# A change to a kernel

A Trainium2 kernel in raw Bass. Each change is traced through the code before it is run; then its result is given, and at the end why.

## The inputs

From the reference program:

~~~python
kernel_name = 'mk_flamingo_gated_d4_seqx_r4_3bc28d'
~~~

The reference program's inputs, by name, type and shape:

~~~text
x: float32 [16, 112, 256]
ctx_1024: float32 [16, 375, 256]
mask_Bx1xSxS2_ik1: int32 [16, 1, 112, 375]
mask_BxSxS2_ff0: float32 [16, 112, 375]
g_xattn: float32 [4]
g_ffn: float32 [4]
L0_xattn_wq: float32 [256, 256]
L0_xattn_wk: float32 [256, 256]
L0_xattn_wv: float32 [256, 256]
L0_xattn_wo: float32 [256, 256]
L0_xattn_bo: float32 [256]
L0_ffn_gate_w: float32 [8, 256]
L0_ffn_gate_b: float32 [8]
L0_ffn_expert_w: float32 [8, 256, 256]
L0_ffn_expert_b: float32 [8, 256]
L1_xattn_wq: float32 [256, 256]
L1_xattn_wk: float32 [256, 256]
L1_xattn_wv: float32 [256, 256]
L1_xattn_wo: float32 [256, 256]
L1_xattn_bq: float32 [256]
L1_xattn_bk: float32 [256]
L1_xattn_bv: float32 [256]
L1_xattn_bo: float32 [256]
L1_ffn_gate_w: float32 [8, 256]
L1_ffn_gate_b: float32 [8]
L1_ffn_expert_w: float32 [8, 256, 256]
L1_ffn_expert_b: float32 [8, 256]
L2_xattn_wq: float32 [256, 256]
L2_xattn_bq: float32 [256]
L2_xattn_wk: float32 [256, 256]
L2_xattn_bk: float32 [256]
L2_xattn_wv: float32 [256, 256]
L2_xattn_bv: float32 [256]
L2_xattn_wo: float32 [256, 256]
L2_xattn_bo: float32 [256]
L2_ffn_w1: float32 [8, 256, 1024]
L2_ffn_b1: float32 [8, 1024]
L2_ffn_w2: float32 [8, 1024, 256]
L2_ffn_b2: float32 [8, 256]
L3_xattn_Wq: float32 [256, 256]
L3_xattn_Wk: float32 [256, 256]
L3_xattn_Wv: float32 [256, 256]
L3_ffn_w_gate: float32 [704, 256]
L3_ffn_w_up: float32 [704, 256]
L3_ffn_w_down: float32 [256, 704]
~~~

## The kernel

This version passes the check below. Parts that the changes do not touch are left out, as marked.

~~~python
from contextlib import ExitStack
import concourse.bass as bass
from concourse import mybir
from concourse.alu_op_type import AluOpType as ALU
ACT = mybir.ActivationFunctionType
F32 = mybir.dt.float32
F16 = mybir.dt.float16
BF16 = mybir.dt.bfloat16
I32 = mybir.dt.int32
U32 = mybir.dt.uint32
AX_X = mybir.AxisListType.X
B = 16
S = 112
SK = 375
D = 256
KC = D // 128
H = 16
HD = D // H
KT = 3
KR = SK // KT
HG = 4
# ... lines 22 to 24 left out
N3 = 704
QB = 16
WR = 88
WT = N3 // WR
# ... lines 29 to 35 stand in the diff
BK_MISC, BK_PV, BK_KV, BK_S, BK_ST = 0, 1, 2, 4, 6
class Shared:
    pass
class Steps:
    def __init__(self, eng, sem):
        self.eng, self.sem, self.n, self.base = eng, sem, 0, 0
# ... lines 42 to 45 left out
    def sync(self):
        self.eng.wait_ge(self.sem, self.base + self.n)
# ... lines 48 to 53 left out
        self.base = 0
        self.n = start + trips * per_trip
def at_least(eng, sem, value):
    if isinstance(value, int) and value <= 0:
        return
    assert isinstance(value, int) or value.min_val > 0
    eng.wait_ge(sem, value)
def carry(eng, g):
    if eng is g.dve:
        eng.memset(g.scratch_dve[0:1, 0:1], 0.0)
    else:
        eng.tensor_tensor(g.scratch[0:1, 2:3], g.scratch[0:1, 3:4], g.scratch[0:1, 4:5], ALU.mult)
def held(eng, g, sem, value):
    if not isinstance(value, int) or value > 0:
        eng.wait_ge(g.s_ready, 1)
        at_least(eng, sem, value)
class Turn:
    def __init__(self, t, u, **on):
        self.t, self.u, self.i, self.on = t, u, t * 2 + u, on
    def half(self, k):
        return self.t + (self.u + k) // 2
def build(nc, a, out):
    ctx = ExitStack()
    with ctx:
        def sb(name, shape, dt, where=ctx):
            return where.enter_context(nc.sbuf_tensor(name, shape, dt))
        def sem(name):
            return ctx.enter_context(nc.semaphore(name))
        ps = ctx.enter_context(nc.psum_tensor("ps", [128, 8, 512], F32))
        g = Shared()
        g.ps = ps
# ... lines 85 to 95 left out
        g.ctxT = sb("ctxT", [128, 2, KC, B * SK], F16)
        g.fw = [sb(f"fw{i}", [128, 4096], F32) for i in range(2)]
        g.xn = [sb(f"xn{i}", [S, D], F32) for i in range(2)]
        g.xnT = [sb(f"xnT{i}", [128, KC, S], F32) for i in range(2)]
# ... lines 100 to 105 stand in the diff
        g.stage_number = 0
        run_stage(nc, g, prepare, nc, a, g)
        attn = ExitStack()
        with attn:
# ... lines 110 to 126 left out
        def sem(name):
            count[0] += 1
            return names.enter_context(nc.semaphore(name, num=used[count[0] - 1]))
        g.sem = sem
# ... lines 131 to 136 left out
def prepare(nc, a, g):
    s_in, s_x, s_mem, s_tanh, s_dve = (g.sem(n) for n in ("s_in", "s_x", "s_mem", "s_tanh", "s_dve0"))
    with nc.Block() as block:
        @block.sync
        def _(sp):
            clear_stale(sp, g)
            sp.dma_start(g.gates[:, :], a["g"].partition_broadcast(128)).then_inc(s_in, 16)
            sp.dma_start(g.x[:, :, :], a["x"].rearrange("b s d -> s b d")).then_inc(s_x, 16)
        @block.gpsimd
        def _(pool):
# ... lines 147 to 149 left out
            pool.affine_select(out=g.ident[:, :], in_=g.ident[:, :], compare_op=ALU.not_equal, fill=1.0,
                               base=0, pattern=[[-1, 128]], channel_multiplier=1).then_inc(s_mem, 1)
        @block.scalar
        def _(act):
# ... lines 154 to 156 left out
        def _(dve):
            step = Steps(dve, s_dve)
            dve.wait_ge(s_x, 16)
# ... lines 160 to 164 left out
def row_stats(dve, g, step, b, updated=None, count=None):
# ... lines 166 to 194 left out
def attention_buffers(nc, g):
    sb = g.sbl
    g.wq = sb("wq", [128, KC, D], F32)
    g.wkv = sb("wkv", [128, 2, KC, D], F32)
    g.wkv_split = sb("wkv_split", [128, 2, 2, KC, D], F16)
    g.wo = sb("wo", [128, HG, D], F32)
    g.wo_flat = sb("wo_flat", [128, KC, D], F32)
    g.bvo = sb("bvo", [1, D], F32)
    g.bq = sb("bq", [128, KC], F32)
    g.bk = sb("bk", [128, KC], F32)
    g.bv = sb("bv", [128, KC], F32)
    g.stage = [sb(f"stage{i}", [128, KC, SK], F32) for i in range(2)]
    g.qf = [sb(f"qf{i}", [128, KC, S], F32) for i in range(2)]
    g.q_split = [sb(f"qs{i}", [128, 2, KC, S], F16) for i in range(2)]
# ... lines 209 to 215 stand in the diff
    g.m_row = [sb(f"m_row{i}", [S, S], F16) for i in range(2)]
# ... lines 217 to 233 stand in the diff
    clipped = layer == 1
# ... lines 235 to 242 stand in the diff
    s_bvo_in = sem("bias_row")
    s_ctx = [sem(f"ctx_loaded{i}") for i in range(2)]
    s_ctx_hi = sem("ctx_high")
    s_ctx_lo = sem("ctx_low")
    s_xn = sem("xn")
    s_t = sem("transposed")
    s_xnT = sem("xnT")
    s_q = sem("q")
# ... lines 251 to 257 stand in the diff
    s_v = sem("v")
    s_vsb = sem("v_copied")
    s_maskin = [sem(f"mask_loaded{i}") for i in range(2)]
    s_mask = sem("mask_add")
    s_s = sem("scores")
# ... lines 263 to 265 left out
    s_mrow = sem("m_row")
    s_mstack = sem("m_stacked")
    s_raw = sem("raw_scores")
    s_clip = sem("clipped")
    s_st = sem("scoresT")
    s_exp = sem("exp")
    s_pv = sem("weighed")
    s_o = sem("o")
    s_wod = sem("wo_done")
    s_x = sem("x_updated")
# ... lines 276 to 286 stand in the diff
        for i in range(-3 if first else -2, 1):
            body(Turn(i // 2, i % 2), stages(i))
        pairs = (B - 4) // 2
        full = stages(1)
        def two(t):
            body(Turn(t, 1), full)
            body(Turn(t + 1, 0), full)
        step.loop(pairs, per_trip, two)
        for i in range(1 + 2 * pairs, B + 1):
            body(Turn(i // 2, i % 2), stages(i))
    with nc.Block() as block:
        @block.sync
        def _(sp):
            clear_stale(sp, g)
            if first:
# ... lines 302 to 325 stand in the diff
                    load_experts(sp, a, g, layer)
                if on["c"] and not (isinstance(i, int) and i + 3 < 2):
                    held(sp, g, s_ctx_lo, i + 2)
                    held(sp, g, s_ctx_hi, i + 2)
# ... lines 330 to 382 stand in the diff
                    b = i + 2
                    pool.wait_ge(s_qf, b + 1)
                    at_least(pool, s_mstack, (i + 1) * HG)
                    if not (isinstance(b, int) and b < 2):
                        pool.wait_ge(s_qdram[par], 16 * (turn.half(0) + 1))
                    carry(pool, g)
                    step(pool.tensor_copy(g.q_split[par][:, 0, :, :], g.qf[par][:, :, :]))
                    step.sync()
                    pool.tensor_tensor(g.q_split[par][:, 1, :, :], g.qf[par][:, :, :], g.q_split[par][:, 0, :, :],
                                       ALU.subtract).then_inc(s_qsplit, 1)
                if on["m"]:
                    q = 1 - par
# ... lines 395 to 404 stand in the diff
            step = Steps(act, s_act)
            act.wait_ge(s_w, 16 * n_w)
            for w in range(2):
                step(act.activation(g.wkv_split[:, w, 0, :, :], g.wkv[:, w, :, :], ACT.Copy))
            if biased:
                step(act.activation(g.bq[:, :], g.bq[:, :], ACT.Copy, scale=SCALE))
# ... lines 411 to 417 stand in the diff
                if kt == 0:
                    at_least(act, s_pv, i * HG + hg - 1)
# ... lines 420 to 445 stand in the diff
                        at_least(act, s_qsplit, b - 1)
                        for m in range(KC):
# ... lines 448 to 453 stand in the diff
                        act.wait_ge(s_v, KT * (i + 1) + kt + 1)
                        if kt == 0:
                            at_least(act, s_pv, i * HG)
                        act.activation(g.v[q][:, kt, :, 0:HD],
                                       ps[0:KR, BK_KV + kt % 2, 0:D].rearrange("p (h d) -> p h d", h=H),
                                       ACT.Copy).then_inc(s_vsb, 1)
# ... lines 460 to 466 stand in the diff
            step = Steps(dve, s_dve)
            dve.wait_ge(s_w, 16 * n_w)
            dve.wait_ge(s_act, 2)
            for w in range(2):
                dve.tensor_tensor(g.wkv_split[:, w, 1, :, :], g.wkv[:, w, :, :], g.wkv_split[:, w, 0, :, :],
                                  ALU.subtract).then_inc(s_wsplit, 1)
            row_rstd(dve, g, step)
            def update(i):
                b = i - 1
                dve.wait_ge(s_wod, b + 1)
# ... lines 477 to 499 stand in the diff
                    normed(dve, g, b, par).then_inc(s_xn, 1)
                    for m in range(KC):
                        dve.wait_ge(s_khi, 2 * b + m + 1)
                        dve.scalar_tensor_tensor(out=g.k_split[par][:, 1, m, :], in0=ps[:, BK_KV + m, 0:SK],
                                                 scalar=g.bk[:, m:m + 1] if biased else 0.0,
                                                 in1=g.k_split[par][:, 0, m, :], op0=ALU.add,
                                                 op1=ALU.subtract).then_inc(s_klo, 1)
                for s in range(SLOTS):
                    if clipped and on["e"] and s < ST_SLOTS:
# ... lines 509 to 514 stand in the diff
                            if h == 0:
# ... lines 516 to 536 stand in the diff
        def _(pe):
            pe.wait_ge(s_w, 16 * n_w)
            if biased:
                for c in range(KC):
                    mm = pe.matmul(ps[0:1, BK_MISC, 0:D], g.bv[:, c:c + 1], g.wo_flat[:, c, :],
# ... lines 542 to 551 stand in the diff
                    for l, r in ((0, 0), (0, 1), (1, 0)):
                        mm = pe.matmul(out, lhs(l, c), rhs(r, c), start=(k == 0), stop=(k == 3 * KC - 1))
                        k += 1
                return mm
# ... lines 556 to 561 stand in the diff
                                   start=(hg == 0), stop=(hg == HG - 1))
                mm.then_inc(s_wod, 1)
            def keys(b, par):
                for m in range(KC):
                    if m == 0:
                        at_least(pe, s_vsb, KT * (b - 1))
                    if isinstance(b, int) and b == 1:
                        pe.wait_ge(s_klo, m + 1)
                    split_products(ps[:, BK_KV + m, 0:SK],
                                   lambda l, c: g.wkv_split[:, 0, l, c, m * 128:(m + 1) * 128],
                                   lambda r, c: g.ctxT[:, r, c, bass.ds(b * SK, SK)]).then_inc(s_k, 1)
            def values(b, kt):
                if kt < 2:
                    if isinstance(b, int):
                        pe.wait_ge(s_klo, min(2 * (b + 1) + kt + 1, 2 * B))
                    else:
                        pe.wait_ge(s_klo, 2 * b + kt + 3)
                else:
                    pe.wait_ge(s_vsb, KT * b + 1)
                if kt == 0 or kt == 1:
                    at_least(pe, s_vsb, KT * b)
                split_products(ps[0:KR, BK_KV + kt % 2, 0:D],
# ... lines 584 to 598 stand in the diff
                hg, kt = s // KT, s % KT
                idx = i * ST_SLOTS + s
                if kt == 0 and not clipped:
                    pe.wait_ge(s_mstack, i * HG + hg + 1)
                at_least(pe, s_exp, idx - 1)
                rows = 96 if clipped else S
                bank = ps[0:KR, BK_ST + s % 2, :]
                for r in range(2):
                    pr = 2 * hg + r
                    mm = pe.matmul(bank[:, 2 * r * S:2 * (r + 1) * S],
                                   g.k_stack[par][0:rows, pr, kt * KR:(kt + 1) * KR],
                                   g.q_stack[par][0:rows, 2 * pr:2 * pr + 2, :],
                                   start=(r == 0), stop=(r == 1), skip_group_check=True)
                mm.then_inc(s_raw if clipped else s_st, 1)
            def shift_and_mask(i, par, s):
                hg, kt = s // KT, s % KT
                if kt == 0:
# ... lines 616 to 624 stand in the diff
                if hg == 0:
                    pe.wait_ge(s_vsb, KT * (i + 1))
                    at_least(pe, s_o, i)
                for j in range(4):
                    for kt in range(KT):
                        mm = pe.matmul(pv[32 * j:32 * j + 32, hg * S:(hg + 1) * S], g.v[par][:, kt, 4 * hg + j, :],
                                       g.p[hg % 2][:, kt, j * S:(j + 1) * S], start=(kt == 0), stop=(kt == KT - 1))
# ... lines 632 to 646 stand in the diff
                        mm = pe.transpose(misc[:, c * S:(c + 1) * S], g.xn[par][:, c * 128:(c + 1) * 128],
# ... lines 648 to 657 stand in the diff
                        for m in range(KC):
                            for c in range(KC):
                                mm = pe.matmul(misc[:, m * S:(m + 1) * S], g.wq[:, c, m * 128:(m + 1) * 128],
# ... lines 661 to 669 left out
                if on["m"]:
                    if clipped:
                        pe.wait_ge(s_negm, i + 2)
                    else:
                        pe.wait_ge(s_max, (i + 2) * H)
                    if on["p"]:
                        pe.wait_ge(s_qf, i + 3)
                    at_least(pe, s_x, i)
                    pe.transpose(misc[0:H, 0:S], g.negm[1 - par][:, :], g.ident[0:S, 0:S]).then_inc(s_mt, 1)
# ... lines 679 to 688 left out
def there(i, end=B):
    return not isinstance(i, int) or 0 <= i < end
def load_experts(sp, a, g, layer):
    sp.dma_start(g.fw[layer][:, :].rearrange("p (c n) -> p c n", c=KC),
                 a[f"ew{layer}"].rearrange("(c p) n -> p c n", p=128)).then_inc(g.s_fw[layer], 16)
def experts_top2(nc, a, g, layer):
    ps = g.ps
    sem = lambda name: g.sem(f"e{layer}_{name}")
    s_w = sem("weights")
    s_const = sem("iota")
# ... lines 699 to 701 left out
    s_biasfree, s_e, s_efree, s_x = sem("bias_added"), sem("expert"), sem("expert_added"), sem("x_updated")
# ... lines 703 to 705 left out
    with local:
        def sb(name, shape, dt=F32):
            return local.enter_context(nc.sbuf_tensor(f"{name}_e{layer}", shape, dt))
# ... lines 709 to 728 left out
        with nc.Block() as block:
            @block.sync
            def _(sp):
                clear_stale(sp, g)
# ... lines 733 to 738 stand in the diff
                          allow_small_or_imprecise_dtypes=True).then_inc(s_const, 1)
            @block.scalar
            def _(act):
                step = Steps(act, s_dve)
                def body(turn):
                    i, par = turn.i, turn.u
                    q = 1 - par
                    if there(i + 1):
                        act.wait_ge(s_t, i + 2)
                        act.activation(g.xnT[q][:, :, :], ps[:, 0, 0:KC * S].rearrange("p (c s) -> p c s", c=KC),
                                       ACT.Copy).then_inc(s_xnT, 1)
# ... lines 750 to 753 left out
                        act.activation(wT[:, :], ps[0:E, 1, 0:S], ACT.Copy).then_inc(s_wTsb, 1)
                skewed(step, 0, -1, B - 1, 7, body)
            @block.vector
            def _(dve):
                step = Steps(dve, s_dve)
                row_rstd(dve, g, step)
                dve.wait_ge(s_w, 48)
                dve.wait_ge(s_const, 1)
                def add_bank(i, par, n):
# ... lines 763 to 765 left out
                    for k in range(2):
                        e = 2 * n + k
                        src, dst = acc[e % 2][:, :], acc[(e + 1) % 2][:, :]
                        if e == E - 1:
                            dst = g.x[:, i, :]
# ... lines 771 to 776 left out
                def body(turn):
# ... lines 778 to 795 left out
                    if there(i + 1):
# ... lines 797 to 816 left out
                        dve.tensor_scalar(w[q][:, :], w1[:, :], rden[:, 1:2], None, ALU.mult).then_inc(s_wt, 1)
# ... lines 818 to 824 left out
            def _(pe):
                pe.wait_ge(s_w, 48)
                pe.wait_ge(g.s_fw[layer], 16)
# ... lines 828 to 864 left out
    par = e.u if isinstance(e, Turn) else e % 2
# ... lines 866 to 873 left out
def experts_dense(nc, a, g):
    ps = g.ps
    sem = lambda name: g.sem(f"d_{name}")
# ... lines 877 to 879 left out
    s_xn, s_t, s_xnT, s_h, s_gelu, s_y, s_x = (sem(n) for n in ("xn", "transposed", "xnT", "h", "gelu", "y", "x"))
# ... lines 881 to 886 left out
    with local:
        def sb(name, shape, dt=F32):
            return local.enter_context(nc.sbuf_tensor(f"{name}_d", shape, dt))
# ... lines 890 to 896 left out
        with nc.Block() as block:
            @block.sync
            def _(sp):
# ... lines 900 to 913 left out
            def _(act):
                act.wait_ge(s_b, 32)
                def body(turn):
                    i, par = turn.i, turn.u
                    q = 1 - par
                    if there(i + 1, E):
                        act.wait_ge(s_t, i + 2)
                        act.activation(xnT[q][:, :, :], ps[:, 0, 0:KC * W].rearrange("p (c s) -> p c s", c=KC),
                                       ACT.Copy).then_inc(s_xnT, 1)
# ... lines 923 to 930 left out
            def _(dve):
# ... lines 932 to 934 left out
                def body(turn):
# ... lines 936 to 940 left out
                    if there(i, E):
                        for r in range(2):
# ... lines 943 to 947 left out
                            dve.scalar_tensor_tensor(out=g.x[:, b, :], in0=ps[0:S, 4 + r, 0:D], scalar=gate,
                                                     in1=acc[r][:, :], op0=ALU.mult, op1=ALU.add).then_inc(s_x, 1)
# ... lines 950 to 953 left out
            def _(pe):
                def body(turn):
# ... lines 956 to 965 left out
                    if there(i, E):
                        pe.wait_ge(s_w2[par], 16 * (turn.half(0) + 1))
# ... lines 968 to 984 left out
def attention_one_head(nc, a, g):
    ps = g.ps
    sem = lambda name: g.sem(f"s_{name}")
    s_w, s_m, s_msb = sem("weights"), sem("wq_wk"), sem("wq_wk_copied")
    s_mask = [sem(f"mask_loaded{i}") for i in range(2)]
    s_ctx = [sem(f"ctx_loaded{i}") for i in range(2)]
    s_xn, s_t, s_xnT, s_u, s_uhi, s_ulo = (sem(n) for n in ("xn", "transposed", "xnT", "u", "u_high", "u_low"))
    s_s, s_sm, s_neg, s_ex, s_p = (sem(n) for n in ("scores", "masked", "neg_max", "exp", "p"))
    s_pt, s_pT, s_c, s_cT, s_y, s_x = (sem(n) for n in ("p_turned", "pT", "p_ctx", "p_ctx_copied", "y", "x"))
    s_dve = sem("dve")
    gate = g.gates[0:S, 3:4]
    sb = g.sbl
    wqk = sb("wqk", [128, 2, KC, D], F32)
    m = sb("wq_wk", [128, KC, D], F32)
    wv = sb("wv3", [128, KC, D], F32)
# ... lines 1000 to 1010 left out
    with nc.Block() as block:
        @block.sync
        def _(sp):
# ... lines 1014 to 1028 left out
        def _(act):
# ... lines 1030 to 1057 left out
        def _(dve):
# ... lines 1059 to 1088 left out
        def _(pe):
# ... lines 1090 to 1149 left out
    step(dve.tensor_reduce(amax, src, AX_X, ALU.max, apply_absolute_value=True))
# ... lines 1151 to 1155 left out
    step(dve.scalar_tensor_tensor(out=scaled, in0=src, scalar=NUDGE, in1=wide(amax), op0=ALU.mult, op1=ALU.mult))
# ... lines 1157 to 1166 left out
def fp4_ffn(nc, a, g, out):
    ps = g.ps
    sem = lambda name: g.sem(f"f_{name}")
    s_w, s_wq, s_wt, s_wsb = sem("weights"), sem("w_rounded"), sem("w_turned"), sem("w_copied")
    s_xq, s_t, s_xqT, s_gu, s_silu, s_hm, s_hq = (sem(n) for n in (
        "x_rounded", "transposed", "xT", "gate_up", "silu", "h", "h_rounded"))
    s_ht, s_hT, s_y, s_x, s_xn, s_dve = (sem(n) for n in ("h_turned", "hT", "y", "x", "xn", "dve"))
    gate = g.gates[0:S, 7:8]
    sb = g.sbl
    HC = -(-N3 // 128)
    LAST = N3 - (HC - 1) * 128
# ... lines 1178 to 1198 left out
    with nc.Block() as block:
        @block.sync
        def _(sp):
# ... lines 1202 to 1215 left out
        def _(act):
# ... lines 1217 to 1245 left out
        def _(dve):
# ... lines 1247 to 1279 left out
        def _(pe):
            n = 0
            for w in range(2):
                pe.wait_ge(s_wq, w + 1)
                for c in range(KC):
                    at_least(pe, s_wsb, n - 1)
                    for t in range(WT):
                        bank = 2 * (n % 2) + t // 4
# ... lines 1288 to 1292 left out
            for k in range(HC):
                rows = 128 if k < HC - 1 else LAST
# ... lines 1295 to 1299 left out
            def body(turn):
# ... lines 1301 to 1308 left out
                if there(i):
                    pe.wait_ge(s_hq, i + 1)
                    at_least(pe, s_hT, i)
                    for k in range(HC):
                        rows = 128 if k < HC - 1 else LAST
# ... lines 1314 to 1371 left out
~~~

## The check

Each version is built for the chip and then run in the instruction-level simulator with its race detector on. The run must end, and the outputs must be finite and agree with the reference within bounds. A version can fail by a data race, a semaphore race, a deadlock, NaN or inf, wrong values, a read of memory that it has not written, or a refusal by the build. The simulator fills memory that was never written with NaN and refuses most reads of bytes that still belong to an earlier tile. The race detector takes semaphore waits and drains, with what follows from them, as order. Queue order serves between TensorE's matmuls and transposes, except in the row-tile case below; on another engine it does not order a compute instruction's write after an earlier compute instruction's read, whatever the distance. It also counts as data races, when nothing orders them, two engines on one PSUM bank and 32-partition quadrant, reads included; two matmuls from different row tiles of one tiling mode into one bank and quadrant; and two Pool instructions in which different Q7 cores both read or both write the same 16 partitions, the cores being counted from each operand's start partition. A wait on an engine's compute instruction covers its earlier compute instructions. Most reads of SBUF or PSUM bytes last written under another tensor's name are refused, padding included.

## Change 1, to the kernel above

~~~diff
--- before.py
+++ after.py
@@ -29,7 +29,8 @@
 EPS = 1e-5
 SEM_SET = 60
 SCALE = HD ** -0.5
-FAR = -1e30
+FAR = -60000.0
+M_ROW = 96
 CLIP = 100.0
 MAGIC = 0.75 * 2.0 ** 23
 NUDGE = 1.0 - 2.0 ** -22
@@ -100,6 +101,9 @@
         g.dram_q = [nc.dram_tensor(f"q_split{i}", (2, D, S), F16, kind="Internal").ap() for i in range(2)]
         g.s_out = sem("s_out")
         g.s_ready = sem("s_ready")
+        g.dram_k = [nc.dram_tensor(f"k_split{i}", (2, D, SK), F16, kind="Internal").ap() for i in range(2)]
+        g.s_aw = [sem(f"attention_weights{i}") for i in range(3)]
+        g.s_wo = [sem(f"attention_wo{i}") for i in range(3)]
         g.s_fw = [sem(f"experts_loaded{i}") for i in range(2)]
         numbers = sorted(s for s in nc.free_semaphores)
         g.sets = [range(numbers[0] + n * SEM_SET, numbers[0] + (n + 1) * SEM_SET) for n in range(2)]
@@ -209,7 +213,7 @@
     g.k_split = [sb(f"ks{i}", [128, 2, KC, SK], F16) for i in range(2)]
     g.k_stack = [sb(f"kst{i}", [S, PAIRS, SK], F16) for i in range(2)]
     g.q_stack = [sb(f"qst{i}", [S, H, S], F16) for i in range(2)]
-    g.m_stack = [sb(f"mst{i}", [S, H, S], F16) for i in range(2)]
+    g.m_stack = [sb(f"mst{i}", [128, H, S], F16) for i in range(2)]
     g.v = [sb(f"v{i}", [KR, KT, H, 32], F32) for i in range(2)]
     g.p = [sb(f"p{i}", [KR, KT, 4 * S], F32) for i in range(2)]
     g.negm = [sb(f"negm{i}", [S, H], F32) for i in range(2)]
@@ -217,17 +221,33 @@
     g.diag = sb("diag", [S, H, S], F16)
     g.sums = sb("sums", [128, 4 * S], F32)
     g.o = [sb(f"o{i}", [128, HG, S], F32) for i in range(2)]
-    g.mask_in = [sb(f"mask_in{i}", [S, SK], I32) for i in range(2)]
-    g.mask_add = [sb(f"mask_add{i}", [S, SK], BF16) for i in range(2)]
-    g.ident4 = sb("ident4", [S, 4, S], BF16)
+    g.mask_in = [sb(f"mask_in{i}", [128, SK], I32) for i in range(2)]
+    g.mask_add = [sb(f"mask_add{i}", [128, SK], F16) for i in range(2)]
+    g.mask_rows = sb("mask_rows", [128, S], F16)
+    g.far = sb("far", [128, 1], F32)
+def load_attention(sp, a, g, n):
+    for k, name in ((0, "wk"), (1, "wv")):
+        sp.dma_start(g.wkv[:, k, :, :], a[f"{name}{n}"].rearrange("(c p) o -> p c o", p=128)).then_inc(g.s_aw[n], 16)
+    sp.dma_start(g.wq[:, :, :], a[f"wq{n}"].rearrange("(c p) o -> p c o", p=128)).then_inc(g.s_aw[n], 16)
+    if n:
+        sp.dma_start(g.wo_flat[:, :, :], a[f"wo{n}"].rearrange("(c p) o -> p c o", p=128)).then_inc(g.s_aw[n], 16)
+        for t, name in ((g.bq, "bq"), (g.bk, "bk"), (g.bv, "bv")):
+            sp.dma_start(t[:, :], a[f"{name}{n}"]).then_inc(g.s_aw[n], 16)
+def load_wo(sp, a, g, n):
+    wo = a[f"wo{n}"].rearrange("(h j d) o -> j d h o", j=4, d=HD)
+    for j in range(4):
+        sp.dma_start(g.wo[32 * j:32 * j + HD, :, :], wo[j]).then_inc(g.s_wo[n], 16)
+    sp.dma_start(g.wo[HD:HD + 1, 0, :], a[f"bo{n}"].rearrange("(o n) -> o n", o=1)).then_inc(g.s_wo[n], 16)
 SLOTS = 16
-Q_SLOT = 2
+Q_SLOT = 1
 V_SLOTS = {3: 0, 5: 1, 8: 2}
+OUT_SLOT = 6
 PV_SLOTS = {4: 0, 7: 1, 10: 2, 13: 3}
-S_SLOTS = {4: [0], 5: [1], 6: [2, 3], 7: [4], 8: [5, 6], 9: [7, 8], 10: [9], 11: [10, 11], 12: [12, 13],
-           13: [14], 14: [15]}
+S_SLOTS = {2: [0], 3: [1], 4: [2], 5: [3], 6: [4, 5], 7: [6], 8: [7], 9: [8, 9], 10: [10], 11: [11],
+           12: [12, 13], 13: [14, 15]}
+FINISH_SLOT, CTX_SLOT = 0, 12
 ST_SLOTS = HG * KT
-STACK_DMAS = 12 + 6
+STACK_DMAS = 3 + 6
 def attention(nc, a, g, layer):
     ps = g.ps
     biased = layer > 0
@@ -235,8 +255,10 @@
     first = layer == 0
     n = f"{layer}"
     sem = lambda name: g.sem(f"a{n}_{name}")
-    s_w = sem("weights")
-    s_wo = sem("wo_rows")
+    s_w, s_wo = g.s_aw[layer], g.s_wo[layer]
+    s_rows = sem("mask_rows")
+    s_const = sem("constants")
+    s_far = sem("masks_zeroed")
     s_wsplit = sem("w_split")
     s_bvo = sem("bias_product")
     s_bvo_sb = sem("bias_copied")
@@ -251,7 +273,8 @@
     s_qf = sem("q_scaled")
     s_qsplit = sem("q_split")
     s_qdram = [sem(f"q_in_dram{i}") for i in range(2)]
-    s_stack = [sem(f"stacked{i}") for i in range(2)]
+    s_kdram = [sem(f"k_in_dram{i}") for i in range(2)]
+    s_stack = [[sem(f"stacked{i}_{c}") for c in range(2)] for i in range(2)]
     s_k = sem("k")
     s_khi = sem("k_high")
     s_klo = sem("k_low")
@@ -276,11 +299,12 @@
     s_dve, s_act, s_pool = sem("dve"), sem("act"), sem("pool")
     gate = g.gates[0:S, layer:layer + 1]
     m_stack = g.m_stack if clipped else g.q_stack
+    lag = 1 if clipped else 0
     mask_d = a["mask"]
     misc = ps[:, BK_MISC, :]
     pv = ps[:, BK_PV, :]
     n_w = 7 if biased else 3
-    n_constants = 14 if first else 0
+    s_read = s_raw if clipped else s_st
     def stages(i):
         return dict(e=0 <= i < B, m=0 <= i + 1 < B, p=0 <= i + 2 < B, c=first and 0 <= i + 3 < B, o=0 <= i - 1 < B)
     def schedule(step, per_trip, body):
@@ -302,24 +326,26 @@
                 for b in range(2):
                     sp.dma_start(g.stage[b][:, :, :], a["ctxT"][:, b * SK:(b + 1) * SK]
                                  .rearrange("(c p) t -> p c t", p=128)).then_inc(s_ctx[b], 16)
-            sp.dma_start(g.wkv[:, 0, :, :], a[f"wk{n}"].rearrange("(c p) o -> p c o", p=128)).then_inc(s_w, 16)
-            sp.dma_start(g.wkv[:, 1, :, :], a[f"wv{n}"].rearrange("(c p) o -> p c o", p=128)).then_inc(s_w, 16)
-            sp.dma_start(g.wq[:, :, :], a[f"wq{n}"].rearrange("(c p) o -> p c o", p=128)).then_inc(s_w, 16)
-            if biased:
-                sp.dma_start(g.wo_flat[:, :, :], a[f"wo{n}"].rearrange("(c p) o -> p c o", p=128)).then_inc(s_w, 16)
-                for t, name in ((g.bq, "bq"), (g.bk, "bk"), (g.bv, "bv")):
-                    sp.dma_start(t[:, :], a[f"{name}{n}"]).then_inc(s_w, 16)
-            held(sp, g, s_pool, 1 if first else 0)
-            wo = a[f"wo{n}"].rearrange("(h j d) o -> j d h o", j=4, d=HD)
-            for j in range(4):
-                sp.dma_start(g.wo[32 * j:32 * j + HD, :, :], wo[j]).then_inc(s_wo, 16)
-            sp.dma_start(g.wo[HD:HD + 1, 0, :], a[f"bo{n}"].rearrange("(o n) -> o n", o=1)).then_inc(s_wo, 16)
+            if first:
+                load_attention(sp, a, g, 0)
+                held(sp, g, s_pool, 1)
+                load_wo(sp, a, g, 0)
             if biased:
                 held(sp, g, s_bvo_sb, 1)
                 sp.dma_start(g.wo[HD + 1:HD + 2, 0, :], g.bvo[0:1, :]).then_inc(s_bvo_in, 16)
-            if layer < 2 and not first:
-                load_experts(sp, a, g, layer)
-            held(sp, g, s_pool, n_constants)
+            if first:
+                held(sp, g, s_const, 1)
+            def load_stack(q, c):
+                for part, half in enumerate((0, 1, 0)):
+                    src = g.dram_k[q][half, c * 128:(c + 1) * 128, :].rearrange("(r p) t -> p r t", p=32)
+                    sp.dma_start(g.k_stack[q][32 * part:32 * part + 32, 4 * c:4 * c + 4, :], src)\
+                        .then_inc(s_stack[q][c], 16)
+                for part, half in enumerate((0, 0, 1)):
+                    src = g.dram_q[q][half, c * 128:(c + 1) * 128, :].rearrange("(r e d) s -> e d r s", e=2, d=HD)
+                    for e in range(2):
+                        p0 = 32 * part + HD * e
+                        dst = g.q_stack[q][p0:p0 + HD, 8 * c:8 * c + 8, :].rearrange("p (r e) s -> p r e s", e=2)
+                        sp.dma_start(dst[:, :, e, :], src[e]).then_inc(s_stack[q][c], 16)
             def body(turn, on):
                 i, par = turn.i, turn.u
                 if first and isinstance(i, int) and i == 0:
@@ -330,53 +356,64 @@
                     b = i + 3
                     sp.dma_start(g.stage[1 - par][:, :, :], a["ctxT"][:, bass.ds(b * SK, SK)]
                                  .rearrange("(c p) t -> p c t", p=128)).then_inc(s_ctx[1 - par], 16)
-                if clipped and on["m"]:
-                    held(sp, g, s_mask, i)
-                    sp.dma_start(g.mask_in[1 - par][:, :], mask_d[i + 1, :, :]).then_inc(s_maskin[1 - par], 16)
                 if on["m"]:
-                    b, q = i + 1, 1 - par
-                    held(sp, g, s_st, (i) * ST_SLOTS)
+                    if there(i - 1):
+                        held(sp, g, s_read, i * ST_SLOTS)
+                    load_stack(1 - par, 1)
+                if on["p"]:
+                    b = i + 2
                     held(sp, g, s_khi, 2 * b + 2)
                     held(sp, g, s_klo, 2 * b + 2)
-                    for part, half in ((0, 0), (1, 1), (2, 0)):
-                        dst = g.k_stack[q][32 * part:32 * part + 32, :, :].rearrange("p (c r) t -> p c r t", c=KC)
-                        for r in range(4):
-                            sp.dma_start(dst[:, :, r, :], g.k_split[q][32 * r:32 * r + 32, half, :, :])\
-                                .then_inc(s_stack[q], 16)
-                    held(sp, g, s_qdram[q], 16 * (turn.half(1) + 1))
-                    for part, half in ((0, 0), (1, 0), (2, 1)):
-                        src = g.dram_q[q][half].rearrange("(r e d) s -> e d r s", e=2, d=HD)
-                        for e in range(2):
-                            p0 = 32 * part + HD * e
-                            dst = g.q_stack[q][p0:p0 + HD, :, :].rearrange("p (r e) s -> p r e s", e=2)
-                            sp.dma_start(dst[:, :, e, :], src[e]).then_inc(s_stack[q], 16)
-                if on["p"]:
-                    b = i + 2
+                    if there(i):
+                        held(sp, g, s_s, i * H + H // 2 + 1)
+                    sp.dma_start(g.dram_k[par].rearrange("h (c p) t -> p h c t", p=128), g.k_split[par][:, :, :, :])\
+                        .then_inc(s_kdram[par], 16)
+                    if clipped:
+                        if there(i):
+                            held(sp, g, s_mask, i + 1)
+                        for r0, p0 in ((0, 0), (M_ROW, M_ROW + H)):
+                            rows = min(S, r0 + M_ROW) - r0
+                            sp.dma_start(g.mask_in[par][p0:p0 + rows, :], mask_d[b, r0:r0 + rows, :])\
+                                .then_inc(s_maskin[par], 16)
                     held(sp, g, s_qsplit, b + 1)
-                    if there(i):
-                        held(sp, g, s_s, i * H + 1)
                     sp.dma_start(g.dram_q[par].rearrange("h (c p) s -> p h c s", p=128), g.q_split[par][:, :, :, :])\
                         .then_inc(s_qdram[par], 16)
+                    if there(i):
+                        held(sp, g, s_read, i * ST_SLOTS + ST_SLOTS // 2)
+                    held(sp, g, s_kdram[par], 16 * (turn.half(2) + 1))
+                    held(sp, g, s_qdram[par], 16 * (turn.half(2) + 1))
+                    load_stack(par, 0)
             schedule(Steps(sp, s_w), 0, body)
         @block.gpsimd
         def _(pool):
             step = Steps(pool, s_pool)
             if first:
-                memsets = [(g.wo[:, :, :], 0.0), (g.diag[0:H, :, :], 0.0), (g.ident4[:, :, :], 0.0)]
+                memsets = [(g.wo[:, :, :], 0.0), (g.mask_rows[:, :], 0.0), (g.diag[0:H, :, :], 0.0)]
                 for i in range(2):
-                    memsets += [(g.k_stack[i][96:S, :, :], 1.0), (g.q_stack[i][:, :, :], 0.0),
-                                (g.m_stack[i][:, :, :], 0.0), (g.v[i][:, :, :, HD:32], 1.0)]
+                    memsets += [(g.k_stack[i][M_ROW:S, :, :], 1.0), (g.q_stack[i][:, :, :], 0.0),
+                                (g.v[i][:, :, :, HD:32], 1.0)]
                 for constant, value in memsets:
                     step(pool.memset(constant, value))
                     step.sync()
                 step(pool.affine_select(out=g.diag[0:H, :, :], in_=g.diag[0:H, :, :], compare_op=ALU.not_equal,
                                         fill=1.0, base=0, pattern=[[-1, H], [0, S]], channel_multiplier=1))
                 step.sync()
-                step(pool.affine_select(out=g.ident4[:, :, :], in_=g.ident4[:, :, :], compare_op=ALU.not_equal,
-                                        fill=1.0, base=0, pattern=[[0, 4], [-1, S]], channel_multiplier=1))
+                step(pool.tensor_copy(g.diag[M_ROW:S, :, :], g.diag[0:H, :, :]))
                 step.sync()
-                step(pool.tensor_copy(g.diag[96:S, :, :], g.diag[0:H, :, :]))
+                pool.memset(g.far[:, :], FAR).then_inc(s_const, 1)
+                pool.wait_ge(s_const, 1)
+                for rows, base in ((slice(0, M_ROW), 0), (slice(M_ROW, 128), M_ROW - H)):
+                    step(pool.affine_select(out=g.mask_rows[rows, :], in_=g.mask_rows[rows, :],
+                                            compare_op=ALU.not_equal, fill=1.0, base=base, pattern=[[-1, S]],
+                                            channel_multiplier=1))
+                    step.sync()
+                step(pool.memset(g.mask_rows[M_ROW:S, :], 0.0))
                 step.sync()
+                pool.memset(g.far[M_ROW:S, :], 1.0).then_inc(s_rows, 1)
+                pool.wait_ge(s_rows, 1)
+                for i in range(2):
+                    step(pool.memset(g.mask_in[i][:, :], 0))
+                    step.sync()
             def body(turn, on):
                 i, par = turn.i, turn.u
                 if on["p"]:
@@ -395,10 +432,10 @@
                     pool.wait_ge(s_mrow, i + 2)
                     pool.wait_ge(s_qsplit, min(i + 3, B) if isinstance(i, int) else i + 3)
                     for hg in range(HG):
-                        pool.tensor_tensor(m_stack[q][96:S, 4 * hg:4 * hg + 4, :],
-                                           g.m_row[q][96:S, :].rearrange("p (o s) -> p o s", o=1)
+                        pool.tensor_tensor(m_stack[q][M_ROW:S, 4 * hg:4 * hg + 4, :],
+                                           g.m_row[q][M_ROW:S, :].rearrange("p (o s) -> p o s", o=1)
                                            .to_broadcast([H, 4, S]),
-                                           g.diag[96:S, 4 * hg:4 * hg + 4, :], ALU.mult).then_inc(s_mstack, 1)
+                                           g.diag[M_ROW:S, 4 * hg:4 * hg + 4, :], ALU.mult).then_inc(s_mstack, 1)
             schedule(step, 2, body)
         @block.scalar
         def _(act):
@@ -411,7 +448,12 @@
                 act.wait_ge(s_bvo, 1)
                 act.activation(g.bvo[0:1, :], ps[0:1, BK_MISC, 0:D], ACT.Copy).then_inc(s_bvo_sb, 1)
             step.sync()
-            def copy_exp(i, par, s):
+            if first:
+                act.wait_ge(s_rows, 1)
+                for i in range(2):
+                    act.activation(g.m_stack[i][:, :, :], g.mask_rows[:, :].rearrange("p (o s) -> p o s", o=1)
+                                   .to_broadcast([128, H, S]), ACT.Copy)
+            def take_exp(i, par, s):
                 idx = i * ST_SLOTS + s
                 hg, kt = s // KT, s % KT
                 act.wait_ge(s_st, idx + 1)
@@ -420,26 +462,20 @@
                 act.activation(g.p[hg % 2][:, kt, :], ps[0:KR, BK_ST + s % 2, 0:4 * S], ACT.Exp).then_inc(s_exp, 1)
             def body(turn, on):
                 i, par = turn.i, turn.u
-                if on["c"]:
-                    b = i + 3
-                    q = 1 - par
-                    act.wait_ge(s_ctx[q], 16 * (turn.half(3) + 1))
-                    act.activation(g.ctxT[:, 0, :, bass.ds(b * SK, SK)], g.stage[q][:, :, :], ACT.Copy)\
-                        .then_inc(s_ctx_hi, 1)
                 if on["p"]:
                     b = i + 2
                     for m in range(KC):
                         act.wait_ge(s_k, 2 * b + m + 1)
                         if m == 0 and not (isinstance(b, int) and b < 2):
-                            act.wait_ge(s_stack[par], STACK_DMAS * 16 * (turn.half(0) + 1))
+                            act.wait_ge(s_kdram[par], 16 * (turn.half(0) + 1))
                         act.activation(g.k_split[par][:, 0, m, :], ps[:, BK_KV + m, 0:SK], ACT.Identity,
                                        bias=g.bk[:, m:m + 1] if biased else 0.0).then_inc(s_khi, 1)
                     act.wait_ge(s_t, b + 1)
                     act.activation(g.xnT[0][:, :, :], misc[:, 0:KC * S].rearrange("p (c s) -> p c s", c=KC),
                                    ACT.Copy).then_inc(s_xnT, 1)
                 for s in range(SLOTS):
-                    if on["e"] and s < ST_SLOTS:
-                        copy_exp(i, par, s)
+                    if on["e"] and lag <= s < ST_SLOTS + lag:
+                        take_exp(i, par, s - lag)
                     if on["p"] and s == Q_SLOT:
                         b = i + 2
                         act.wait_ge(s_q, b + 1)
@@ -448,6 +484,12 @@
                             ins = act.activation(g.qf[par][:, m, :], misc[:, m * S:(m + 1) * S], ACT.Identity,
                                                  scale=SCALE, bias=g.bq[:, m:m + 1] if biased else 0.0)
                         ins.then_inc(s_qf, 1)
+                    if on["c"] and s == CTX_SLOT:
+                        b = i + 3
+                        q = 1 - par
+                        act.wait_ge(s_ctx[q], 16 * (turn.half(3) + 1))
+                        act.activation(g.ctxT[:, 0, :, bass.ds(b * SK, SK)], g.stage[q][:, :, :], ACT.Copy)\
+                            .then_inc(s_ctx_hi, 1)
                     if on["m"] and s in V_SLOTS:
                         kt = V_SLOTS[s]
                         q = 1 - par
@@ -460,7 +502,7 @@
                 if on["m"]:
                     act.wait_ge(s_mt, i + 2)
                     at_least(act, s_mstack, i * HG)
-                    act.activation(g.m_row[1 - par][96:S, :], misc[0:H, 0:S], ACT.Copy).then_inc(s_mrow, 1)
+                    act.activation(g.m_row[1 - par][M_ROW:S, :], misc[0:H, 0:S], ACT.Copy).then_inc(s_mrow, 1)
             schedule(step, 0, body)
         @block.vector
         def _(dve):
@@ -477,23 +519,17 @@
                 dve.scalar_tensor_tensor(out=g.x[:, b, :], in0=misc[0:S, 0:D], scalar=gate, in1=g.x[:, b, :],
                                          op0=ALU.mult, op1=ALU.add).then_inc(s_x, 1)
                 row_stats(dve, g, step, b, s_x, b + 1)
+            def finish(b, par):
+                dve.wait_ge(s_pv, (b + 1) * HG)
+                carry(dve, g)
+                step(dve.stream_shuffle(g.sums[:, :], pv[:, 0:4 * S], [HD + k % HD for k in range(32)]))
+                step.sync()
+                step(dve.reciprocal(g.sums[:, :], g.sums[:, :]))
+                step.sync()
+                dve.tensor_tensor(g.o[par][:, :, :], pv[:, 0:4 * S].rearrange("p (h s) -> p h s", h=HG),
+                                  g.sums[:, :].rearrange("p (h s) -> p h s", h=HG), ALU.mult).then_inc(s_o, 1)
             def body(turn, on):
                 i, par = turn.i, turn.u
-                if on["o"]:
-                    update(i)
-                if on["c"]:
-                    b = i + 3
-                    q = 1 - par
-                    dve.wait_ge(s_ctx_hi, b + 1)
-                    cols = bass.ds(b * SK, SK)
-                    dve.tensor_tensor(g.ctxT[:, 1, :, cols], g.stage[q][:, :, :], g.ctxT[:, 0, :, cols],
-                                      ALU.subtract).then_inc(s_ctx_lo, 1)
-                if clipped and on["m"]:
-                    q = 1 - par
-                    dve.wait_ge(s_maskin[q], 16 * (turn.half(1) + 1))
-                    at_least(dve, s_st, i * ST_SLOTS)
-                    dve.tensor_scalar(g.mask_add[q][:, :], g.mask_in[q][:, :], 0.0, FAR, ALU.is_equal, ALU.mult)\
-                        .then_inc(s_mask, 1)
                 if on["p"]:
                     b = i + 2
                     at_least(dve, s_t, b - 1)
@@ -509,6 +545,8 @@
                         dve.wait_ge(s_raw, i * ST_SLOTS + s + 1)
                         st = ps[0:KR, BK_ST + s % 2, 0:4 * S]
                         dve.tensor_scalar(st, st, -CLIP, CLIP, ALU.max, ALU.min).then_inc(s_clip, 1)
+                    if on["o"] and s == FINISH_SLOT:
+                        finish(i - 1, 1 - par)
                     if on["m"]:
                         for h in S_SLOTS.get(s, []):
                             dve.wait_ge(s_s, (i + 1) * H + h + 1)
@@ -516,21 +554,26 @@
                                 at_least(dve, s_mt, i)
                             dve.tensor_reduce(g.negm[1 - par][:, h:h + 1], ps[0:S, BK_S + h % 2, 0:SK], AX_X,
                                               ALU.max, negate=True).then_inc(s_max, 1)
+                    if on["o"] and s == OUT_SLOT + 1:
+                        update(i)
+                    if on["c"] and s == CTX_SLOT:
+                        b = i + 3
+                        q = 1 - par
+                        dve.wait_ge(s_ctx_hi, b + 1)
+                        cols = bass.ds(b * SK, SK)
+                        dve.tensor_tensor(g.ctxT[:, 1, :, cols], g.stage[q][:, :, :], g.ctxT[:, 0, :, cols],
+                                          ALU.subtract).then_inc(s_ctx_lo, 1)
                 if on["m"]:
                     negm = g.negm[1 - par][:, :]
                     if clipped:
                         dve.wait_ge(s_max, (i + 2) * H)
                         dve.tensor_scalar(negm, negm, -CLIP, CLIP, ALU.max, ALU.min).then_inc(s_negm, 1)
-                if on["e"]:
-                    dve.wait_ge(s_pv, (i + 1) * HG)
-                    carry(dve, g)
-                    step(dve.stream_shuffle(g.sums[:, :], pv[:, 0:4 * S], [HD + k % HD for k in range(32)]))
-                    step.sync()
-                    step(dve.reciprocal(g.sums[:, :], g.sums[:, :]))
-                    step.sync()
-                    dve.tensor_tensor(g.o[par][:, :, :], pv[:, 0:4 * S].rearrange("p (h s) -> p h s", h=HG),
-                                      g.sums[:, :].rearrange("p (h s) -> p h s", h=HG), ALU.mult).then_inc(s_o, 1)
-            schedule(step, 10, body)
+                if clipped and on["p"]:
+                    dve.wait_ge(s_maskin[par], 32 * (turn.half(2) + 1))
+                    at_least(dve, s_st, (i + 1) * ST_SLOTS)
+                    dve.tensor_scalar(g.mask_add[par][:, :], g.mask_in[par][:, :], 0.0, g.far[:, 0:1], ALU.is_equal,
+                                      ALU.mult).then_inc(s_mask, 1)
+            schedule(step, 2 * 5, body)
             dve.wait_ge(s_x, B)
             step.sync()
         @block.tensor
@@ -542,10 +585,9 @@
                                    start=(c == 0), stop=(c == KC - 1))
                 mm.then_inc(s_bvo, 1)
                 pe.wait_ge(s_bvo_sb, 1)
-                pe.wait_ge(s_bvo_in, 16)
             pe.wait_ge(s_wsplit, 2)
-            pe.wait_ge(s_wo, 16 * 5)
-            at_least(pe, s_pool, n_constants)
+            if first:
+                pe.wait_ge(s_const, 1)
             def split_products(out, lhs, rhs):
                 k = 0
                 for c in range(KC):
@@ -556,6 +598,10 @@
             def project_out(i, par):
                 b = i - 1
                 pe.wait_ge(s_o, b + 1)
+                pe.wait_ge(s_wo, 16 * 5)
+                if biased:
+                    pe.wait_ge(s_bvo_in, 16)
+                pe.wait_ge(s_qf, min(i + 3, B) if isinstance(i, int) else i + 3)
                 pe.wait_ge(s_mrow, min(i + 1, B) if isinstance(i, int) else i + 1)
                 for hg in range(HG):
                     mm = pe.matmul(misc[0:S, 0:D], g.o[1 - par][:, hg, :], g.wo[:, hg, :],
@@ -584,15 +630,16 @@
                                lambda l, c: g.ctxT[:, l, c, bass.ds(b * SK + kt * KR, KR)],
                                lambda r, c: g.wkv_split[:, 1, r, c, :]).then_inc(s_v, 1)
             def scores(turn, b, q, h):
+                if h % (H // 2) == 0:
+                    pe.wait_ge(s_stack[q][h // (H // 2)], STACK_DMAS * 16 * (turn.half(1) + 1))
                 if h == 0:
-                    pe.wait_ge(s_stack[q], STACK_DMAS * 16 * (turn.half(1) + 1))
                     if clipped:
                         pe.wait_ge(s_mask, b + 1)
                 at_least(pe, s_max, b * H + h - 1)
                 mm = pe.matmul(ps[0:S, BK_S + h % 2, 0:SK], g.q_stack[q][0:96, h, :], g.k_stack[q][0:96, h // 2, :],
                                start=True, stop=not clipped)
                 if clipped:
-                    mm = pe.matmul(ps[0:S, BK_S + h % 2, 0:SK], g.ident4[:, 0, :], g.mask_add[q][:, :],
+                    mm = pe.matmul(ps[0:S, BK_S + h % 2, 0:SK], g.mask_rows[:, :], g.mask_add[q][:, :],
                                    start=False, stop=True)
                 mm.then_inc(s_s, 1)
             def turned_scores(i, par, s):
@@ -616,9 +663,7 @@
                     pe.wait_ge(s_mstack, i * HG + hg + 1)
                 pe.wait_ge(s_clip, i * ST_SLOTS + s + 1)
                 bank = ps[0:KR, BK_ST + s % 2, 0:4 * S]
-                pe.matmul(bank, g.k_stack[par][0:S, 0, kt * KR:(kt + 1) * KR],
-                          g.m_stack[par][:, 4 * hg:4 * hg + 4, :], start=False, stop=False, skip_group_check=True)
-                pe.matmul(bank, g.mask_add[par][:, kt * KR:(kt + 1) * KR], g.ident4[:, :, :],
+                pe.matmul(bank, g.mask_add[par][:, kt * KR:(kt + 1) * KR], g.m_stack[par][:, 4 * hg:4 * hg + 4, :],
                           start=False, stop=True, skip_group_check=True).then_inc(s_st, 1)
             def weigh(i, par, hg):
                 pe.wait_ge(s_exp, i * ST_SLOTS + (hg + 1) * KT)
@@ -632,15 +677,12 @@
                 mm.then_inc(s_pv, 1)
             def body(turn, on):
                 i, par = turn.i, turn.u
-                if on["o"]:
-                    project_out(i, par)
                 if on["p"]:
                     b = i + 2
                     if first:
                         pe.wait_ge(s_ctx_lo, b + 1)
                     keys(b, par)
                     pe.wait_ge(s_xn, b + 1)
-                    at_least(pe, s_x, i)
                     at_least(pe, s_mrow, i + 1)
                     at_least(pe, s_qf, i + 2)
                     for c in range(KC):
@@ -648,10 +690,12 @@
                                           g.ident[0:S, 0:S])
                     mm.then_inc(s_t, 1)
                 for s in range(SLOTS):
+                    if clipped and on["e"] and lag <= s < ST_SLOTS + lag:
+                        shift_and_mask(i, par, s - lag)
                     if on["e"] and s < ST_SLOTS:
                         turned_scores(i, par, s)
-                        if clipped:
-                            shift_and_mask(i, par, s)
+                    if on["o"] and s == OUT_SLOT:
+                        project_out(i, par)
                     if on["p"] and s == Q_SLOT:
                         b = i + 2
                         pe.wait_ge(s_xnT, b + 1)
@@ -733,6 +777,10 @@
                 sp.dma_start(gw[:, :, :], a[f"gw{layer}"].rearrange("(c p) e -> p c e", p=128)).then_inc(s_w, 16)
                 sp.dma_start(gb[:, :], a[f"gb{layer}"].partition_broadcast(S)).then_inc(s_w, 16)
                 sp.dma_start(eb[:, :], a[f"eb{layer}"]).then_inc(s_w, 16)
+                load_attention(sp, a, g, layer + 1)
+                load_wo(sp, a, g, layer + 1)
+                if layer == 0:
+                    load_experts(sp, a, g, 1)
             @block.gpsimd
             def _(pool):
                 pool.iota(iota[:, :], [[1, E]], base=0, channel_multiplier=0,
~~~

### Trace

1. The hunks in order:
- `FAR` -60000, `M_ROW` 96.
- `dram_k`, and semaphores `s_aw`, `s_wo` outside the stage sets.
- `m_stack`, `mask_in`, `mask_add` at 128 partitions; `mask_rows`, `far` new; `ident4` gone; loader functions and slot tables.
- Semaphores `s_rows`, `s_const`, `s_far`, `s_kdram`, four `s_stack`.
- SP: split stacks through DRAM, two mask DMAs.
- Pool: new constants.
- Act: fills `m_stack`, lagged exp, context copy at slot 12.
- DVE: `finish` at slot 0, `update` at slot 7, mask at the end.
- PE: `project_out` at slot 6, one shift matmul, lagged.
- Experts: load the next attention's weights.

2. Mask layout. The first `affine_select` puts the identity in rows 0..95. The second starts at 96 with base 80: relative channel 16 (partition 112) hits column 96 and channel 31 hits 111. Rows 96..111 are then zeroed. DMAs fill `mask_in[0:96]` and `mask_in[112:128]` (r0=96, 16 rows); rows 96..111 stay 0 from the memset. `far` is 1.0 there, so `mask_add` rows 96..111 equal 1 and multiply `m_row*diag` in `m_stack`. Scores use `mask_rows`, zero on those rows. The sums match the old pair of matmuls. -60000 is 1875*32, exact in fp16.

3. Are all bytes written first? `m_stack` is filled by Act on all 128 rows after `s_rows`, whose increment follows the synced `mask_rows` writes. Pool writes rows 96..111 only in layer 1. `far` and `mask_in` are first used in layer 1. `far` is fp32 [P,1], a legal pointer scalar beside an immediate on VectorE; the Trainium skill's Vector page allows a per-partition operand. Pool pieces starting at 96 use other cores than whole-tile ones; among the constants each pair is parted by `step.sync` or a wait on `s_const` or `s_rows`. Closed.

4. Does `s_const` cover what 14 steps covered? It follows `wo`, `diag`, `k_stack`, `q_stack`, `v` and the diag copy, all synced. SP waits for it before stacks, PE before matmuls. `load_wo` waits `s_pool` 1, the `wo` memset. Yes.

5. Stack counts. `load_stack` issues 3 + 3*2 = 9 DMAs; `STACK_DMAS` is 9. PE waits 144*(half(1)+1) at h=0 and h=8 on separate semaphores. K source row 32r+p lands in pair 4c+r, as before; q halves 0,0,1 match.

6. Can a lower-half load overwrite live operands? At stage i it writes pairs 0..3 and heads 0..7 of item i's stack. Those serve hg 0 and 1, items 0..5; SP waits `s_read` 12i+6. The upper half at stage i replaces item i-1 after `s_read` 12i. For i=0 no item -1 exists; for i=1 the value is 12. `s_read` is `s_raw` in layer 1, where the shift matmul no longer reads `k_stack`. Ordered.

7. DRAM reuse. Item i+2 overwrites `dram_k[par]` after `s_s` 16i+9. Score h=8 of item i waited for `s_stack[q][1]`, and h=0 for half 0, so both reads have landed. The loads wait `s_kdram` and `s_qdram` at the full count, as the Trainium skill's DMA page demands for a DMA reading another's output. Act reuses `k_split[par]` after 16*(half(0)+1): i=0 gives 16, item 0's dump. DVE's low half follows `s_khi`.

8. Bank misc. In stage i: transposes, q at slot 1, `project_out` at slot 6, `negm` transpose last. Transposes wait `s_mrow` i+1; q waits `s_xnT`; `project_out` waits `s_qf` i+3; the last waits `s_x` i, which follows `update(i)`. The removed `at_least(pe, s_x, i)` is not needed at the transposes, since `project_out` now follows them; `s_mrow` i+1 carries `s_x` i-1, from `update(i-1)`. At i=15 and 16 there is no `m`: could `project_out(16)` meet the DVE read of `update(15)`? It waits `s_o` 16, from `finish(15)`, later on DVE than that update. Closed.

9. Bank pv. `weigh` at hg 0 waits `s_o` i, signalled by `finish(i-1)` at slot 0 of stage i; PE reaches it at slot 4. `finish(i-1, 1-par)` writes the `o` half that PE reads. Reuse of `sums` is ordered through `s_pv`, whose matmuls waited on `s_o`. Stage 16 has `o`, so item 15 is finished. Per trip there are still five steps a body, 10 in all; the row-statistics body itself is in left-out lines.

10. Lagged pipeline in layer 1. PE slot s: shift s-1 after `s_clip`, raw s after `s_exp` idx-1. Slot 2: shift 1 needs clip 1 (DVE slot 1); raw 2 needs exp 0 (Act slot 1), which needs shift 0 (PE slot 1). Slot 12 shifts item 11; `weigh` 3 is at slot 13. Accumulation stays in bank s%2 and the next start hits the other bank. Act's q at slot 1 needs only exp 0 before it. No cycle.

11. Other cycles. SP stage i first waits (layer 0) for `s_ctx_lo` i+2, DVE slot 12 of stage i-1, then loads the upper half for PE's h=8 at slot 9. DVE slot 12 of i-1 needs stacks issued by SP in i-2 and early i-1. The chain runs backwards only. Slot tables list h 0..15 once.

12. Mask timing. DVE ends stage i with `mask_add[par]` for item i+2 after `s_st` 12(i+1), so item i's shifts are done. `s_maskin` gets 32 per item and the wait is 32*(half(2)+1); i=-2 gives 32. The next DMAs wait `s_mask` i+1. No foreign increment can satisfy a wait.

13. Weights. The counts are 3 and 7 on `s_aw`, 5 on `s_wo`; PE waits 80 and `s_bvo_in` before `project_out`. The experts stage writes `wkv`, `wq`, `wo` and the biases, last read in the previous attention stage; the buffers persist, since constants are set only in layer 0. The stage boundary helper and some expert buffers are in left-out lines; nothing printed in experts touches these names. About 50 semaphores sit in a set of 60. SBUF shrinks: 896 bytes of `ident4` give way to 228.

14. Weighing. No printed line yields a fault. The riskiest new access is the lower-half stack load over item i in use, closed by `held(sp, g, s_read, i * ST_SLOTS + ST_SLOTS // 2)`. What remains is the hidden stage boundary and any use of `FAR` in the left-out one-head lines. The forecast is a pass.

Verdict before the run: it passes the check (chance of passing: 80 in 100).

### Result

The version passed the check.

## Why change 1 passed

A near version failed with a data race:

~~~text
RaceCondition: Single-core race (core 0)
READ(k_split0) without proper synchronization with prior op WRITE(k_split0) that updates a0_k_in_dram0 to 16, but this READ only waited on a0_k_in_dram0 >= 0. Both are SDMA packets (numbered per (queue, engine) ring, over the whole run, in the order their producers registered them): prior is packets on HWDGE queue of SP (qSPDynamicHW) engines 0,1,2,3,4,5,6,7,8,9,10,11,12,13,14,15 (#12 on engine 0); current is packets on HWDGE queue of SP (qSPDynamicHW) engines 0,1,2,3,4,5,6,7,8,9,10,11,12,13,14,15 (#14 on engine 0): the two DMAs spray these bytes over their engines differently (or the simulato [cut]
[cut]
~~~

From that version to this one (the hunks that bear on the fault; 10 others are left out):

~~~diff
--- before.py
+++ after.py
@@ -375,13 +381,7 @@
                     if there(i):
                         held(sp, g, s_read, i * ST_SLOTS + ST_SLOTS // 2)
-                    held(sp, g, s_kdram[par], 16 * (turn.half(2)))
-                    held(sp, g, s_qdram[par], 16 * (turn.half(2)))
+                    held(sp, g, s_kdram[par], 16 * (turn.half(2) + 1))
+                    held(sp, g, s_qdram[par], 16 * (turn.half(2) + 1))
                     load_stack(par, 0)
-                if on["c"] and not (isinstance(i, int) and i + 3 < 2):
-                    held(sp, g, s_ctx_lo, i + 2)
-                    held(sp, g, s_ctx_hi, i + 2)
-                    b = i + 3
-                    sp.dma_start(g.stage[1 - par][:, :, :], a["ctxT"][:, bass.ds(b * SK, SK)]
-                                 .rearrange("(c p) t -> p c t", p=128)).then_inc(s_ctx[1 - par], 16)
             schedule(Steps(sp, s_w), 0, body)
         @block.gpsimd
~~~

The easiest place to break is the new round trip through DRAM. SP writes `g.dram_k[par]` and, in the same body, `load_stack(par, 0)` reads it back. Both DMAs sit on SP's queue, and the Trainium skill's DMA page says that the same queue or engine does not order them; only the full completion count does.

The line that holds is `held(sp, g, s_kdram[par], 16 * (turn.half(2) + 1))`, with its twin on `s_qdram`. At i = -2 the turn is t = -1, u = 0, so `half(2)` is 0 and the wait is for 16, which is this body's own write.

The near version waited for `16 * (turn.half(2))`. At i = -2 that is 0, so `held` emits no wait at all. Its message says exactly this: a READ of `k_split0`, the DRAM tensor, after a WRITE that takes `a0_k_in_dram0` to 16, "but this READ only waited on a0_k_in_dram0 >= 0", both DMAs on SP's queue. The other change printed in that diff, the context load at the end of SP's body, is not what the message names.

The upper half is read one body later and is covered by the same SP wait. Overwriting is held by `s_s` at 16i+9, since score h = 8 has already waited for both stack semaphores.

On a chip. No chip run of this version is shown, and a pass in the simulator leaves that open.

The trace in hindsight. The forecast was right. Step 7 decides it: it names the waits on `s_kdram` and `s_qdram` "at the full count", though without working the first trip, where the value is 16.

Step 11 is false in "DVE slot 12 of stage i-1". Stage j splits item j+3, so `s_ctx_lo` reaches i+2 in stage i-2; the chain still runs backwards.

Step 14 calls the overwrite by the lower half the riskiest access; the near run failed at the read after write instead. The pass settles, for the simulator, the doubts about the hidden stage boundary and the `FAR` uses. Steps 9 and 13 rested partly on left-out lines: the statistics steps, the semaphore total and the experts' buffers.

To carry over. When a kernel writes a DRAM buffer by DMA and reads it back in the same body, work out the read's wait value on the first trip and check that it counts that body's own write; sharing SP's queue gives no order.
